# A change to a kernel

A Trainium2 kernel in Tile for eight cores. Each change is traced through the code before it is run; then its result is given, and at the end why.

## The inputs

From the reference program:

~~~python
kernel_name = 'mk_adj_ffn_d2_adj_r2_eb4aef'
~~~

The reference program's inputs, by name, type and shape, before any split over the cores:

~~~text
x: bfloat16 [8192, 128]
adj: bfloat16 [8192, 8192]
L0_gnn_W: bfloat16 [128, 128]
L0_ffn_gate_w: bfloat16 [128, 8]
L0_ffn_gate_b: bfloat16 [8]
L0_ffn_W1: bfloat16 [8, 128, 256]
L0_ffn_b1: bfloat16 [8, 256]
L0_ffn_W2: bfloat16 [8, 256, 128]
L0_ffn_b2: bfloat16 [8, 128]
L1_gnn_weight: bfloat16 [256, 128]
L1_gnn_bias: bfloat16 [128]
L1_ffn_Wg: bfloat16 [128, 8]
L1_ffn_bg: bfloat16 [8]
L1_ffn_W1: bfloat16 [8, 128, 256]
L1_ffn_b1: bfloat16 [8, 256]
L1_ffn_W2: bfloat16 [8, 256, 128]
L1_ffn_b2: bfloat16 [8, 128]
~~~

## The kernel

This version passes the check below.

~~~python
import concourse.bass as bass
import concourse.tile as tile
from concourse import mybir
BF = mybir.dt.bfloat16
F32 = mybir.dt.float32
ALU = mybir.AluOpType
ACTF = mybir.ActivationFunctionType
ET = mybir.EngineType
AXX = mybir.AxisListType.X
GROUPS = [list(range(8))]
P = 128
NT = 8
NR = 8
EPS = 1e-5
AB = 20
STAGES = [(t, 0, 4) for t in range(6)] + [(6, 0, 2), (6, 2, 2), (7, 0, 2), (7, 2, 2)]
def input_shard_spec():
    return {"adj": (("core_a", "core_b", "hbm"), None)}
def kernel(tc, ins, outs):
    nc = tc.nc
    x, adj, out = ins["x"], ins["adj"], outs[0]
    PE, DVE, ACT, POOL = nc.tensor, nc.vector, nc.scalar, nc.gpsimd
    with (
        tc.sbuf_pool(name="const", bufs=1) as cp,
        tc.sbuf_pool(name="keep", bufs=1) as kp,
        tc.psum_pool(name="acc", bufs=2) as accp,
        tc.psum_pool(name="ph", bufs=3) as php,
        tc.psum_pool(name="py", bufs=2) as pyp,
        tc.psum_pool(name="misc", bufs=1) as mp,
        tc.sbuf_pool(name="small", bufs=2) as sp,
        tc.manual_schedule(engines={ET.PE, ET.DVE, ET.Activation, ET.Pool, ET.SP}),
    ):
        adjT = kp.tile([P, NT, 32, P], F32, name="adjT")
        adjv = adjT[:].bitcast(BF).rearrange("p t b (m q) -> p t b m q", q=2)
        xown = kp.tile([P, NT, P], BF, name="xown")
        xcur = kp.tile([P, NT, P], F32, name="xcur")
        xs = kp.tile([P, NR, NT, P], BF, name="xs")
        yall = xs
        ymine = kp.tile([P, NT, P], BF, name="ymine")
        dis = kp.tile([P, NT], F32, name="dis")
        oall = adjT[:, 0, :, :].bitcast(BF).rearrange("p b m -> p (b m)").rearrange(
            "p (r i d) -> p r i d", r=NR, i=NT)
        omine = ymine
        r0 = nc.sync.partition_id() * 1024
        nc.sync.dma_start(out=xown[:].rearrange("p (g q) d -> p g (q d)", q=2),
                          in_=x[bass.ds(r0, 1024), :].rearrange("(g p q) d -> p g (q d)", p=P, q=2))
        idf = cp.tile([P, P], F32, name="idf")
        idb = cp.tile([P, P], BF, name="idb")
        POOL.memset(idf[:], 0.0)
        POOL.affine_select(out=idf[:], in_=idf[:], compare_op=ALU.not_equal, fill=1.0,
                           base=0, pattern=[[-1, P]], channel_multiplier=1)
        mhalf = cp.tile([P, 8], F32, name="mhalf")
        POOL.memset(mhalf[:], -0.5)
        onec = cp.tile([P, 1], BF, name="onec")
        DVE.memset(onec[:], 1.0)
        ones1 = cp.tile([1, P], BF, name="ones1")
        DVE.memset(ones1[:], 1.0)
        def rstd(dst, var):
            n = var.shape[1]
            POOL.tensor_scalar(dst, var, EPS, None, ALU.add)
            POOL.tensor_tensor(dst, dst, mhalf[:, 0:n], ALU.pow)
        def ln_tile(mv, i, src):
            bn_one(mv, i, src)()
        def bn_one(mv, i, src):
            st = sp.tile([P, 6], F32, name="bnst", bufs=4)
            DVE.bn_stats(st[:], src)
            return lambda: DVE.bn_aggr(mv[:, i, :], st[:])
        def ln_pair(mv, i, srcs):
            for f in [bn_one(mv, i + n, srcs[n]) for n in range(2)]:
                f()
            rstd(mv[:, i:i + 2, 1], mv[:, i:i + 2, 1])
        w0T = cp.tile([P, P], BF, name="w0T")
        w1g = cp.tile([P, 2, P], BF, name="w1g")
        biasg = cp.tile([1, P], BF, name="biasg")
        W1_0 = cp.tile([P, 8, 256], BF, name="W1_0")
        W2_0 = cp.tile([P, 8, 256], BF, name="W2_0")
        wv = xs[:, :, 0:4, :].rearrange("p g j d -> p g (j d)")
        W1 = [W1_0[:], wv[:, :, 0:256]]
        W2 = [W2_0[:], wv[:, :, 256:512]]
        GB = [cp.tile([P, 8], F32, name=f"GB_{l}") for l in range(2)]
        B1 = [cp.tile([P, 16], F32, name=f"B1_{l}") for l in range(2)]
        B2 = [cp.tile([8, P], BF, name=f"B2_{l}") for l in range(2)]
        zrow = cp.tile([1, 512], BF, name="zrow")
        names = [("L0_ffn_gate_w", "L0_ffn_gate_b", "L0_ffn_W1", "L0_ffn_b1", "L0_ffn_W2", "L0_ffn_b2"),
                 ("L1_ffn_Wg", "L1_ffn_bg", "L1_ffn_W1", "L1_ffn_b1", "L1_ffn_W2", "L1_ffn_b2")]
        raww = cp.tile([P, P], BF, name="raww")
        rawg = [cp.tile([P, 8], BF, name=f"rawg{l}") for l in range(2)]
        rawgb = [cp.tile([1, 8], BF, name=f"rawgb{l}") for l in range(2)]
        rawb = [cp.tile([16, P], BF, name=f"rawb{l}") for l in range(2)]
        dn = cp.tile([P, NT], F32, name="dn")
        cwd = nc.dram_tensor("cw_rows", [2, 2, 8, 512], BF)
        def small_loads():
            yield raww[:], ins["L0_gnn_W"][:, :]
            yield w1g[:], ins["L1_gnn_weight"].rearrange("(t p) f -> p t f", p=P)
            yield biasg[:], ins["L1_gnn_bias"].rearrange("(o f) -> o f", o=1)
            for l in range(2):
                g, gb, a, b, c, d = names[l]
                yield rawg[l][:], ins[g][:, :]
                yield rawgb[l][:], ins[gb].rearrange("(o f) -> o f", o=1)
                yield rawb[l][:], ins[b].rearrange("e (t p) -> (e t) p", p=P)
                yield B2[l][:], ins[d][:, :]
        smalls = small_loads()
        def load_small(n):
            for _ in range(n):
                nxt = next(smalls, None)
                if nxt is not None:
                    nc.sync.dma_start(out=nxt[0], in_=nxt[1])
        def prep_small():
            pw = php.tile([P, P], BF, name="pw", tag="ph")
            PE.transpose(pw[:, 0:P], raww[:], idb[:])
            ACT.copy(w0T[:], pw[:, 0:P])
            yield
            for l in range(2):
                pg = php.tile([P, 8], F32, name="pg", tag="ph")
                PE.matmul(pg[:], lhsT=ones1[:], rhs=rawgb[l][:], start=True, stop=True)
                ACT.copy(GB[l][:], pg[:])
                yield
                pb = php.tile([P, 16], BF, name="pb", tag="ph")
                PE.transpose(pb[:, 0:16], rawb[l][:], idb[0:16, 0:16])
                ACT.copy(B1[l][:], pb[:, 0:16])
                yield
        def load_weights(l, q):
            q.dma_start(out=W1[l], in_=ins[names[l][2]].rearrange("e d h -> d e h"))
            for t in range(2):
                q.dma_start(out=W2[l][:, :, t * P:(t + 1) * P],
                                  in_=ins[names[l][4]].rearrange("e (t p) d -> t p e d", p=P)[t])
        acc = [accp.tile([P, 512], F32, name=f"acc0_{h}", tag="acc") for h in range(2)]
        with (
            tc.sbuf_pool(name="stage", bufs=4) as stp,
            tc.sbuf_pool(name="pha", bufs=1) as pa,
        ):
            junk = pa.tile([P, 2, AB * 32], BF, name="junk")
            colall = pa.tile([P, len(STAGES), 8], F32, name="colall")
            rsA = pa.tile([P, NT, 4], F32, name="rsA")
            adjr = adj.rearrange("(t u m) (a j) -> t u a m j", u=4, m=32, a=4)
            stages = {}
            def load(t):
                for u in range(4):
                    st = stp.tile([P, 2048], BF, name="st")
                    nc.sync.dma_start(out=st[:], in_=adjr[t, u])
                    stages[t, u] = st
            def flip(t, u):
                st = stages.pop((t, u))
                DVE.transpose(adjT[:, t, :, 32 * u:32 * u + 32],
                              st[:].bitcast(F32).rearrange("p (r b k) -> p b r k", r=2, k=16))
                ACT.activation(junk[:], st[:].rearrange("p (r f) -> p r f", r=2)[:, :, 0:AB * 32],
                               ACTF.Copy, accum_out=rsA[:, t, u:u + 1])
            def slots(s):
                t, u0, nu = STAGES[s]
                return [(4 * t + u, q, xs[:, 4 * (t % 2) + u, 2 * (t // 2) + q, :])
                        for u in range(u0, u0 + nu) for q in range(2)]
            fill = []
            def drain(cols, least=0, h=None):
                least = cols - least
                n = 0
                while n < len(fill) and cols > 0:
                    if h is None or fill[n][2] == h:
                        c, f, _ = fill.pop(n)
                        f()
                        cols -= c
                    else:
                        n += 1
                if cols > least:
                    pw = php.tile([P, 512], F32, name="pwarm", tag="ph")
                while cols > least:
                    PE.matmul(pw[:], lhsT=idb[:], rhs=adjv[:, 0, 0:4, :, 0], start=True, stop=True)
                    cols -= 512
            def old_new(s):
                t, u0, nu = STAGES[s]
                c0, w = 32 * u0, 32 * nu
                def piece(b, q, xsl):
                    def f():
                        PE.matmul(acc[t // 4][:, (t % 4) * P + c0:(t % 4) * P + c0 + w], lhsT=xsl,
                                  rhs=adjv[:, t, b, c0:c0 + w, q], start=False, stop=False)
                    return f
                for j in sorted(scaled):
                    for sl in slots(j):
                        fill.append((w, piece(*sl), t // 4))
            scaled, summed = set(), set()
            def new_k(s):
                t, u0, nu = STAGES[max(summed)]
                end = 32 * (u0 + nu)
                full = t + 1 if end == P else t
                def piece(h, b, q, xsl, last):
                    a, z = 4 * h, min(4 * h + 4, full)
                    part = end if full == t and t // 4 == h else 0
                    def f():
                        if z > a:
                            PE.matmul(acc[h][:, 0:(z - a) * P], lhsT=xsl, rhs=adjv[:, a:z, b, :, q],
                                      start=False, stop=last)
                        if part:
                            o = (t % 4) * P
                            PE.matmul(acc[h][:, o:o + end], lhsT=xsl, rhs=adjv[:, t, b, 0:end, q],
                                      start=False, stop=False)
                    c = max(z - a, 0) * P + part
                    if c:
                        fill.append((c, f, h))
                sl = slots(s)
                for n, (b, q, xsl) in enumerate(sl):
                    for h in range(2):
                        piece(h, b, q, xsl, s == len(STAGES) - 1 and n == len(sl) - 1)
                scaled.add(s)
            ccm = tc.collective(replica_groups=GROUPS, shared_outs=[colall[:], xs[:]], sems=len(STAGES) + 1)
            cc = ccm.__enter__()
            sems = cc.sems
            load(0)
            load(1)
            DVE.memset(zrow[:], 0.0)
            for h in range(2):
                PE.matmul(acc[h][:], lhsT=zrow[:, 0:P], rhs=zrow[:], start=True, stop=False)
            warm = sp.tile([P, 1], F32, name="warm")
            ACT.activation(warm[:], mhalf[:, 0:1], ACTF.Gelu)
            mv0 = sp.tile([P, NT, 2], F32, name="mv0")
            for h in range(2):
                for f in [bn_one(mv0, i, xown[:, i, :]) for i in range(4 * h, 4 * h + 4)]:
                    f()
                rstd(mv0[:, 4 * h:4 * h + 4, 1], mv0[:, 4 * h:4 * h + 4, 1])
            flip(0, 0)
            for i in range(NT):
                DVE.tensor_scalar(ymine[:, i, :], xown[:, i, :], mv0[:, i, 0:1], mv0[:, i, 1:2],
                                  ALU.subtract, ALU.mult)
            incx = cc.remote_dma_broadcast_einops(xs[:], ymine[:], remote_sem=sems[-1],
                                                  repeat="R (g k) t d -> S (R k) g t d", sizes={"g": 8})
            flip(0, 1)
            selw = cp.tile([P, 32], F32, name="selw")
            DVE.tensor_reduce(selw[:], idf[:].rearrange("p (a m) -> p m a", a=4), AXX, ALU.add)
            gsel = cp.tile([P, 8], F32, name="gsel")
            DVE.tensor_reduce(gsel[:].rearrange("p (u q) -> p u q", q=2),
                              idf[:].rearrange("p (u k q) -> p u q k", u=4, q=2), AXX, ALU.add)
            ksel = cp.tile([P, 16], F32, name="ksel")
            DVE.tensor_reduce(ksel[:], idf[:].rearrange("p (u k q) -> p k u q", u=4, q=2),
                              mybir.AxisListType.XY, ALU.add)
            DVE.tensor_copy(idb[:], idf[:])
            pds, pscs, incs = {}, {}, {}
            def ev_sum(s):
                t, u0, nu = STAGES[s]
                a, z = 32 * u0, 32 * (u0 + nu)
                pd = pds[s] = php.tile([P, 1], F32, name="pd", tag="ph")
                for b in range(AB, 32):
                    for q in range(2):
                        PE.matmul(pd[a:z], lhsT=adjv[:, t, b, a:z, q], rhs=onec[:],
                                  start=(b == AB and q == 0), stop=False)
                for u in range(u0, u0 + nu):
                    PE.matmul(pd[32 * u:32 * u + 32], lhsT=selw[:], rhs=rsA[:, t, u:u + 1],
                              start=False, stop=True, tile_position=(0, 32 * u))
                old_new(s)
                summed.add(s)
            def ev_deg(s):
                t, u0, nu = STAGES[s]
                a, z = 32 * u0, 32 * (u0 + nu)
                deg = sp.tile([P, 1], F32, name="deg")
                ACT.copy(deg[a:z], pds[s][a:z])
                POOL.tensor_tensor(dn[a:z, t:t + 1], deg[a:z], mhalf[a:z, 0:1], ALU.pow)
                gd = gds[s] = sp.tile([P, 8], F32, name="gd")
                POOL.tensor_scalar(gd[a:z], gsel[a:z], dn[a:z, t:t + 1], None, ALU.mult)
            gds = {}
            def ev_psc(s):
                t, u0, nu = STAGES[s]
                a, z = 32 * u0, 32 * (u0 + nu)
                psc = pscs[s] = pyp.tile([16, 8], F32, name="psc", tag="py")
                PE.matmul(psc[:, 0:2 * nu], lhsT=ksel[a:z], rhs=gds[s][a:z, 2 * u0:2 * (u0 + nu)], start=True, stop=True)
            def ev_row(s):
                n = 2 * STAGES[s][2]
                row = sp.tile([16, 8], F32, name="row")
                ACT.copy(row[:, 0:n], pscs[s][:, 0:n])
                incs[s] = cc.remote_dma_broadcast_einops(colall[:, s, 0:n], row[:, 0:n], remote_sem=sems[s],
                                                         repeat="R k c -> S (R k) c")
            def ev_wait(s):
                if s == 0:
                    cc.wait_inc(sems[-1], incx, acquire=[xs[:]])
                cc.wait_inc(sems[s], incs[s], acquire=[colall[:, s, 0:2 * STAGES[s][2]]])
            def ev_scale(s):
                for n, (b, q, xsl) in enumerate(slots(s)):
                    c = colall[:, s, n:n + 1]
                    if s < 6 and n >= 6:
                        POOL.tensor_scalar(xsl, xsl, c, None, ALU.mult)
                    else:
                        DVE.tensor_scalar(xsl, xsl, c, None, ALU.mult)
                new_k(s)
            def ev_dis(t):
                h0 = 64 * (t % 2)
                pdis = pyp.tile([P, 2], F32, name="pdis", tag="py")
                for q in range(2):
                    PE.matmul(pdis[h0:h0 + 64, q:q + 1],
                              lhsT=idf[:].rearrange("p (k q) -> p q k", q=2)[:, q, :], rhs=dn[:, t:t + 1],
                              start=True, stop=True)
                ACT.copy(dis[h0:h0 + 64, 2 * (t // 2):2 * (t // 2) + 2], pdis[h0:h0 + 64, :])
            prep = prep_small()
            order = [(t, u) for t in range(NT) for u in range(4)]
            end = {s: 4 * t + u0 + nu - 1 for s, (t, u0, nu) in enumerate(STAGES)}
            LS = len(STAGES) - 1
            for n, (t, u) in enumerate(order):
                if u == 0:
                    if t + 2 < NT:
                        load(t + 2)
                    if t:
                        load_small(3)
                if n >= 2:
                    flip(t, u)
                for s in range(LS, -1, -1):
                    for f, d in ((ev_sum, 0), (ev_deg, 0), (ev_psc, 1), (ev_row, 1), (ev_wait, 3), (ev_scale, 4)):
                        if n == end[s] + d:
                            f(s)
                if u == 3 and t >= 1:
                    ev_dis(t - 1)
                if n >= 21:
                    next(prep, None)
                ends = n in end.values()
                drain((1700 if ends else 2700) if n >= 16 else 2000, 1200 if n >= 12 else 0)
            s = LS
            drain(2000, 0, 0)
            ev_psc(s)
            ev_row(s)
            ev_wait(s - 1)
            ev_scale(s - 1)
            ev_dis(NT - 1)
            load_weights(0, nc.scalar)
            left = 4800
            for h in range(2):
                n = min(left, sum(c for c, _, hh in fill if hh == h))
                drain(n, 0, h)
                left -= n
            ev_wait(s)
            ev_scale(s)
            drain(10 ** 9, 0, 0)
            ccm.__exit__(None, None, None)
        with (
            tc.sbuf_pool(name="hid", bufs=11) as hp,
            tc.sbuf_pool(name="cwb", bufs=4) as cbp,
            tc.sbuf_pool(name="work", bufs=2) as wk,
        ):
            class Half:
                pass
            def run(fs):
                for f in fs:
                    f()
            def unpermute(half, a):
                aggT = wk.tile([P, 512], BF, name="aggT")
                ACT.copy(aggT[:].rearrange("d (g q p) -> d g q p", g=2, q=2),
                         a[half][:].rearrange("d (g p q) -> d g q p", g=2, q=2))
                return aggT
            def norm_in(half, upd):
                S = Half()
                S.half, S.h, S.cb, S.xf, S.weighted = half, {}, {}, [], set()
                S.nd = 4
                mv = sp.tile([P, 4, 2], F32, name="mv")
                def step1(i):
                    upd(i)
                    upd(i + 1)
                def step2(i):
                    ln_pair(mv, i, [xcur[:, half * 4 + i + n, :] for n in range(2)])
                def xf(i, eng):
                    x_ = wk.tile([P, P], F32, name="xf", bufs=4)
                    eng.tensor_scalar(x_[:], xcur[:, half * 4 + i, :], mv[:, i, 0:1], mv[:, i, 1:2],
                                      ALU.subtract, ALU.mult)
                    S.xf.append(x_)
                S.upd = [lambda i=i: step1(i) for i in (0, 2)]
                S.ln = [lambda i=i: step2(i) for i in (0, 2)]
                S.xfs = lambda *engs: [xf(i, e) for i, e in enumerate(engs)]
                return S
            def norm_T(S, now=True):
                pt = php.tile([P, 4, P], F32, name="ptn", tag="ph")
                for i in range(4):
                    PE.transpose(pt[:, i, :], S.xf[i][:], idf[:])
                S.xb = wk.tile([P, 512], BF, name="xnT")
                S.xlo = wk.tile([P, 512], BF, name="xlo", bufs=1)
                ACT.copy(S.xb[:], pt[:].rearrange("p a b -> p (a b)"))
                S.low = lambda: DVE.tensor_tensor(S.xlo[:], pt[:].rearrange("p a b -> p (a b)"), S.xb[:], ALU.subtract)
                if now:
                    S.low()
            def bc(ap):
                return ap.unsqueeze(2).broadcast_to([P, 4, 8])
            def logits(l, S):
                S.pl = mp.tile([P, 4, 8], F32, name="pl", tag="misc")
                for i in range(4):
                    for n, t in enumerate((S.xb, S.xlo)):
                        PE.matmul(S.pl[:, i, :], lhsT=t[:, i * P:(i + 1) * P], rhs=rawg[l][:], start=(n == 0), stop=(n == 1))
            def route1(l, S):
                logits(l, S)
                lg = S.lg = sp.tile([P, 4, 8], F32, name="lg")
                top = sp.tile([P, 4, 8], F32, name="top")
                S.m = sp.tile([P, 4, 8], F32, name="m")
                DVE.tensor_tensor(lg[:], S.pl[:], GB[l][:].unsqueeze(1).broadcast_to([P, 4, 8]), ALU.add)
                for i in range(4):
                    DVE.max(top[:, i, :], lg[:, i, :])
                if l == 0:
                    S.sh = sp.tile([P, 4, 8], F32, name="sh")
                    DVE.tensor_tensor(S.sh[:], lg[:], bc(top[:, :, 0]), ALU.subtract)
                DVE.tensor_tensor(S.m[:], lg[:], bc(top[:, :, 1]), ALU.is_ge)
                S.cw = S.m
                S.cwb = sp.tile([P, 4, 8], BF, name="cwb")
                if l:
                    DVE.tensor_copy(S.cwb[:], S.m[:])
            def route2(S):
                sh, m = S.sh, S.m
                th = sp.tile([P, 4, 8], F32, name="th")
                ex = sp.tile([P, 4, 8], F32, name="ex")
                ssum = sp.tile([P, 4], F32, name="ssum")
                rsum = sp.tile([P, 4], F32, name="rsum")
                S.cw = sp.tile([P, 4, 8], F32, name="cw")
                ACT.activation(th[:], sh[:], ACTF.Tanh, scale=0.5)
                DVE.tensor_scalar(sh[:], th[:], -1.0, 1.0, ALU.mult, ALU.add)
                DVE.reciprocal(sh[:], sh[:])
                DVE.scalar_tensor_tensor(ex[:], th[:], 1.0, sh[:], ALU.add, ALU.mult)
                DVE.tensor_reduce(ssum[:], ex[:], AXX, ALU.add)
                DVE.tensor_tensor(m[:], m[:], ex[:], ALU.mult)
                DVE.reciprocal(rsum[:], ssum[:])
                DVE.tensor_tensor(S.cw[:], m[:], bc(rsum[:]), ALU.mult)
                DVE.tensor_tensor(S.cwb[:], m[:], bc(rsum[:]), ALU.mult)
            def rows(l, S, copy):
                pc = mp.tile([8, 512], BF, name="pc", tag="misc")
                for i in range(4):
                    PE.transpose(pc[:, i * P:(i + 1) * P], S.cwb[:, i, :], idb[:])
                S.cwT = sp.tile([8, 512], BF, name="cwT")
                copy(S.cwT[:], pc[:])
            def spread(l, S):
                nc.sync.dma_start(out=cwd[l, S.half], in_=S.cwT[:])
                for e in range(S.nd, 8, 2):
                    t = cbp.tile([P, 2, 512], BF, name="cb")
                    nc.sync.dma_start(out=t[:], in_=cwd[l, S.half][e:e + 2, :].unsqueeze(0).broadcast_to([P, 2, 512]))
                    S.cb[e], S.cb[e + 1] = t[:, 0, :], t[:, 1, :]
            def mm1(l, S, u, warm):
                e, hh = u // 2, u % 2
                if hh == 0:
                    S.h[e] = hp.tile([P, 2, 512], BF, name="hT")
                ph = php.tile([P, 512], F32, name="ph", tag="ph")
                if warm:
                    PE.matmul(ph[:, 0:256], lhsT=idb[:], rhs=adjv[:, 4:6, 0, :, 0], start=True, stop=True)
                PE.matmul(ph[:], lhsT=W1[l][:, e, hh * P:(hh + 1) * P], rhs=S.xb[:], start=True, stop=True)
                ACT.activation(S.h[e][:, hh, :], ph[:], ACTF.Gelu, bias=B1[l][:, u:u + 1])
            def direct(l, S, e):
                py = pyp.tile([P, 4, P], F32, name="pyd", tag="py")
                for i in range(4):
                    for hh in range(2):
                        PE.matmul(py[:, i, :], lhsT=S.h[e][:, hh, i * P:(i + 1) * P],
                                  rhs=W2[l][:, e, hh * P:(hh + 1) * P], start=(hh == 0), stop=(hh == 1))
                for i in range(4):
                    ii = S.half * 4 + i
                    DVE.scalar_tensor_tensor(xcur[:, ii, :], py[:, i, :], S.cw[:, i, e:e + 1], xcur[:, ii, :],
                                             ALU.mult, ALU.add)
            def weight(S, e, c=slice(0, 2)):
                h = S.h[e]
                DVE.tensor_tensor(h[:, c, :], h[:, c, :], S.cb[e].unsqueeze(1).broadcast_to([P, c.stop - c.start, 512]),
                                  ALU.mult)
            def before(S, e):
                weight(S, e)
                S.weighted.add(e)
            def scaled(l, S, e):
                h = S.h[e]
                cuts = (slice(0, 1), slice(1, 2)) if e == 7 else (slice(0, 2),)
                if e == S.nd:
                    S.py = pyp.tile([P, 4, P], F32, name="py", tag="py")
                    PE.matmul(S.py[:].rearrange("p a b -> p (a b)"), lhsT=zrow[:, 0:P], rhs=zrow[:], start=True, stop=False)
                    for i in range(4):
                        PE.matmul(S.py[:, i, :], lhsT=S.cwT[:, i * P:(i + 1) * P], rhs=B2[l][:], start=False, stop=False)
                for c in cuts:
                    if e not in S.weighted:
                        weight(S, e, c)
                    for i in range(4):
                        for hh in range(c.start, c.stop):
                            PE.matmul(S.py[:, i, :], lhsT=h[:, hh, i * P:(i + 1) * P],
                                      rhs=W2[l][:, e, hh * P:(hh + 1) * P], start=False,
                                      stop=(e == 7 and i == 3 and hh == 1))
            def add_py(S, i, to):
                ii = 4 * S.half + i
                DVE.tensor_tensor(to[:, ii:ii + 2, :], S.py[:, i:i + 2, :], xcur[:, ii:ii + 2, :], ALU.add)
            def expert(l, S, e):
                (direct if e < S.nd else scaled)(l, S, e)
            def layer(l, S0, S1, steps, warm):
                for u in range(34):
                    if u < 32:
                        mm1(l, (S0, S1)[u // 16], u % 16, u in warm)
                    for v, f in steps:
                        if v == u:
                            f()
            def experts(l, S, units):
                return [(u, lambda e=e: expert(l, S, e)) for e, u in enumerate(units)]
            cc0, waits = [], []
            def upd0(half, po):
                def f(i):
                    ii = half * 4 + i
                    DVE.scalar_tensor_tensor(xcur[:, ii, :], po[:, i, :], dis[:, ii:ii + 1], xown[:, ii, :],
                                             ALU.mult, ALU.add)
                return f
            def start0(half, aggT):
                po = pyp.tile([P, 4, P], F32, name="po", tag="py")
                for i in range(4):
                    PE.matmul(po[:, i, :], lhsT=aggT[:, i * P:(i + 1) * P], rhs=w0T[:], start=True, stop=True)
                return norm_in(half, upd0(half, po))
            def open0():
                ccm = tc.collective(replica_groups=GROUPS, shared_outs=[xs[:]], sems=4)
                cc0.extend([ccm, ccm.__enter__()])
            def norm_y(S, i):
                if i == 0:
                    S.mvy = sp.tile([P, 4, 2], F32, name="mvy")
                add_py(S, i, xcur)
                ln_pair(S.mvy, i, [xcur[:, S.half * 4 + i + n, :] for n in range(2)])
            def send_y(S, i):
                i0 = S.half * 4 + i
                for n in range(2):
                    DVE.tensor_scalar(ymine[:, i0 + n, :], xcur[:, i0 + n, :], S.mvy[:, i + n, 0:1],
                                      S.mvy[:, i + n, 1:2], ALU.subtract, ALU.mult)
                cc = cc0[1]
                yv, sem = yall[:, :, i0:i0 + 2, :], cc.sems[i0 // 2]
                inc = cc.remote_dma_broadcast_einops(yv, ymine[:, i0:i0 + 2, :], sizes={"g": 8},
                                                     remote_sem=sem, repeat="R (g k) i d -> S (R k) g i d")
                waits.append(lambda: cc.wait_inc(sem, inc, acquire=[yv]))
            def finish_y(S):
                for f in (norm_y, send_y):
                    for i in (0, 2):
                        f(S, i)
            S0 = start0(0, unpermute(0, acc))
            for a, b in zip(S0.upd, S0.ln):
                a()
                b()
            S0.xfs(DVE, DVE, DVE, DVE)
            drain(5600)
            norm_T(S0)
            drain(1100)
            agg1 = []
            S1 = Half()
            def epi1():
                S1.__dict__.update(start0(1, agg1.pop()).__dict__)
                run(S1.upd)
            def epi1b():
                run(S1.ln)
                S1.xfs(POOL, POOL, POOL, POOL)
            acc1 = [accp.tile([P, 512], F32, name=f"acc1_{h}", tag="acc") for h in range(2)]
            def gnn1(kh, h):
                for jp in (4 * kh, 4 * kh + 2):
                    for g in range(8):
                        for j in (jp, jp + 1):
                            PE.matmul(acc1[h][:], lhsT=yall[:, g, j, :],
                                      rhs=adjv[:, 4 * h:4 * h + 4, 8 * (j // 2) + g, :, j % 2],
                                      start=(kh == 0 and g == 0 and j == 0),
                                      stop=(kh == 1 and g == 7 and j == 7))
                            yield
            first = gnn1(0, 0)
            def begin():
                run(waits)
                del waits[:]
            def some0(n):
                for _ in range(n):
                    next(first, None)
            def turn():
                epi1()
                for e in range(4, 7):
                    before(S0, e)
                    expert(0, S0, e)
                expert(0, S0, 7)
                run(S1.ln)
                norm_y(S0, 0)
                norm_y(S0, 2)
                S1.xfs(DVE, DVE, DVE, DVE)
                open0()
                send_y(S0, 0)
                send_y(S0, 2)
                norm_T(S1)
            S0.nd = 2
            steps = [(u, lambda: drain(650)) for u in range(12)] + [
                (1, lambda: route1(0, S0)),
                (2, lambda: route2(S0)),
                (5, lambda: rows(0, S0, ACT.copy)),
                (5, lambda: spread(0, S0)),
                (12, lambda: (drain(10 ** 9), agg1.append(unpermute(1, acc)))),
            ] + experts(0, S0, [6, 8, 13, 14]) + [
                (15, turn),
                (19, lambda: route1(0, S1)),
                (22, lambda: route2(S1)),
                (25, lambda: rows(0, S1, ACT.copy)),
                (25, lambda: spread(0, S1)),
                (22, begin),
            ] + [(u, lambda: some0(1)) for u in range(22, 32)] + experts(0, S1, [26, 27, 28, 30])
            for e in range(4, 8):
                steps += [(32, lambda: some0(3)), (32, lambda e=e: expert(0, S1, e))]
            steps.append((33, lambda: finish_y(S1)))
            layer(0, S0, S1, steps, ())
            y1T = []
            def own_T(half):
                pt = mp.tile([P, 512], BF, name="pty", tag="misc")
                for i in range(4):
                    PE.transpose(pt[:, i * P:(i + 1) * P], ymine[:, half * 4 + i, :], idb[:])
                yTk = xown[:, 4 * half:4 * half + 4, :].rearrange("p i d -> p (i d)")
                ACT.copy(yTk, pt[:])
                y1T.append(yTk)
            own_T(0)
            some0(100)
            begin()
            cc0[0].__exit__(None, None, None)
            own_T(1)
            for _ in gnn1(0, 1):
                pass
            load_weights(1, nc.sync)
            for _ in gnn1(1, 0):
                pass
            ccm = tc.collective(replica_groups=GROUPS, shared_outs=[adjT[:, 0, :, :]], sems=4)
            cc = ccm.__enter__()
            sems = cc.sems
            ov = out.rearrange("(r g p q) d -> g p r (q d)", r=NR, g=4, q=2)
            def project(half, aggT):
                po = pyp.tile([P, 4, P], F32, name="po", tag="py")
                PE.matmul(po[:], lhsT=ones1[:], rhs=biasg[:].unsqueeze(1).broadcast_to([1, 4, P]), start=True, stop=False)
                for i in range(4):
                    PE.matmul(po[:, i, :], lhsT=y1T[half][:, i * P:(i + 1) * P], rhs=w1g[:, 0, :], start=False, stop=False)
                    PE.matmul(po[:, i, :], lhsT=aggT[:, i * P:(i + 1) * P], rhs=w1g[:, 1, :], start=False, stop=(i == 3))
                def f(i):
                    ii = half * 4 + i
                    DVE.scalar_tensor_tensor(xcur[:, ii, :], po[:, i, :], 0.0, xcur[:, ii, :], ALU.max, ALU.add)
                S = norm_in(half, f)
                for a, b in zip(S.upd, S.ln):
                    a()
                    b()
                return S
            rest = gnn1(1, 1)
            def some(n):
                for _ in range(n):
                    next(rest, None)
            def out_add(S):
                for i in (0, 2):
                    add_py(S, i, ymine)
            def send_out(S):
                w = []
                for i in (0, 2):
                    i0 = S.half * 4 + i
                    o, sem = oall[:, :, i0:i0 + 2, :], sems[i0 // 2]
                    inc = cc.remote_dma_broadcast_einops(o, ymine[:, i0:i0 + 2, :], remote_sem=sem,
                                                         repeat="R p i d -> S p R i d")
                    w.append((o, sem, inc, i0 // 2))
                for o, sem, inc, c in w:
                    cc.wait_inc(sem, inc, acquire=[o])
                    nc.sync.dma_start(out=ov[c], in_=oall[:, :, 2 * c:2 * c + 2, :].rearrange("p r q d -> p r (q d)"))
            aggT = unpermute(0, acc1)
            some(3)
            T0 = project(0, aggT)
            T0.xfs(DVE, DVE, DVE, DVE)
            some(13)
            T0.nd = 0
            norm_T(T0)
            some(5)
            route1(1, T0)
            some(4)
            rows(1, T0, DVE.tensor_copy)
            spread(1, T0)
            some(100)
            agg1.append(unpermute(1, acc1))
            T1 = Half()
            def epi2():
                T1.__dict__.update(project(1, agg1.pop()).__dict__)
                T1.nd = 2
                T1.xfs(DVE, DVE, DVE, DVE)
            steps = [
                (2, epi2),
                (2, lambda: before(T0, 0)),
                (8, lambda: norm_T(T1)),
                (13, lambda: route1(1, T1)),
                (15, lambda: rows(1, T1, DVE.tensor_copy)),
                (15, lambda: spread(1, T1)),
            ] + experts(1, T0, [9, 10, 11, 13, 14, 16, 17, 18]) + [
                (18, lambda: out_add(T0)),
                (20, lambda: send_out(T0)),
            ] + experts(1, T1, [20, 22, 24, 25, 27, 29, 31, 32]) + [(33, lambda: (out_add(T1), send_out(T1)))]
            layer(1, T0, T1, steps, set(range(6)))
            ccm.__exit__(None, None, None)
~~~

## The check

Each version is built for the chip and then run in the instruction-level simulator with its race detector on. The run must end, and the outputs must be finite and agree with the reference within bounds. A version can fail by a data race, a semaphore race, a deadlock, NaN or inf, wrong values, a read of memory that it has not written, or a refusal by the build. The simulator fills memory that was never written with NaN and refuses most reads of bytes that still belong to an earlier tile. Tile gives a tile its slot at its first write; tiles of one tag take their slots in the order in which the code first writes them, while other ready work may be reordered; a deadlock over slots is found when the kernel is built. The race detector takes semaphore waits and drains, with what follows from them, as order. Queue order serves between TensorE's matmuls and transposes, except in the row-tile case below; on another engine it does not order a compute instruction's write after an earlier compute instruction's read, whatever the distance. It also counts as data races, when nothing orders them, two engines on one PSUM bank and 32-partition quadrant, reads included; two matmuls from different row tiles of one tiling mode into one bank and quadrant; and two Pool instructions in which different Q7 cores both read or both write the same 16 partitions, the cores being counted from each operand's start partition. A wait on an engine's compute instruction covers its earlier compute instructions. Most reads of SBUF or PSUM bytes last written under another tensor's name are refused, padding included.

## Change 1, to the kernel above

~~~diff
--- before.py
+++ after.py
@@ -12,7 +12,7 @@
 NT = 8
 NR = 8
 EPS = 1e-5
-AB = 20
+AB = 22
 STAGES = [(t, 0, 4) for t in range(6)] + [(6, 0, 2), (6, 2, 2), (7, 0, 2), (7, 2, 2)]
 def input_shard_spec():
     return {"adj": (("core_a", "core_b", "hbm"), None)}
@@ -650,14 +650,14 @@
                 T1.xfs(DVE, DVE, DVE, DVE)
             steps = [
                 (2, epi2),
-                (2, lambda: before(T0, 0)),
-                (8, lambda: norm_T(T1)),
-                (13, lambda: route1(1, T1)),
-                (15, lambda: rows(1, T1, DVE.tensor_copy)),
-                (15, lambda: spread(1, T1)),
-            ] + experts(1, T0, [9, 10, 11, 13, 14, 16, 17, 18]) + [
-                (18, lambda: out_add(T0)),
-                (20, lambda: send_out(T0)),
-            ] + experts(1, T1, [20, 22, 24, 25, 27, 29, 31, 32]) + [(33, lambda: (out_add(T1), send_out(T1)))]
+                (4, lambda: (before(T0, 0), before(T0, 1))),
+                (9, lambda: norm_T(T1)),
+                (15, lambda: route1(1, T1)),
+                (17, lambda: rows(1, T1, DVE.tensor_copy)),
+                (17, lambda: spread(1, T1)),
+            ] + experts(1, T0, [12, 13, 14, 15, 17, 18, 19, 20]) + [
+                (20, lambda: out_add(T0)),
+                (22, lambda: send_out(T0)),
+            ] + experts(1, T1, [22, 23, 25, 27, 29, 31, 32, 33]) + [(33, lambda: (out_add(T1), send_out(T1)))]
             layer(1, T0, T1, steps, set(range(6)))
             ccm.__exit__(None, None, None)
~~~

### Trace

1. The diff, hunk by hunk.
 - `AB = 20` becomes 22. It touches `junk` (pool `pha`), the ACT row sum into `rsA`, and the block range and start flag of the `pd` matmuls (tag `ph`).
 - The layer-1 steps move. `before(T0, 0)` goes from unit 2 to 4 and `before(T0, 1)` joins it. `norm_T(T1)` goes 8→9, `route1` 13→15, and `rows`/`spread` 15→17. T0 experts go to 12..20, `out_add` to 20, `send_out` to 22, and T1 experts to 22..33. Tags touched: `hT` (11 slots), `cb` (4), `py` (2), `ph` (3), `misc` (1), plus SP queue order.

2. AB: is any adjacency column counted twice or lost? `flip` views fp32 `st` as `(r b k)` with r=2, b=32, k=16, so a block is 16 fp32, or 32 bf16, in each half. ACT sums `[:, :, 0:AB*32]`, which is 704 of 1024 bf16 per half, exactly blocks 0..21. PE takes `range(AB, 32)`, blocks 22..31, with two q each: 20 matmuls. The union is all 32 blocks and the overlap is empty. `start=(b == AB and q == 0)` still fires on the first matmul, at b=22. The `selw` matmuls then add `rsA`.

3. Shapes and space for AB. `junk` is `[P, 2, AB * 32]`, so its 2×704 matches the input view. It goes from 2560 to 2816 bytes, plus 256. The stage scope holds 4×4096 + 2816 + 320 + 128 = 19648 bytes. The later scope holds 11×2048 + 4×2048 + work (2048+2048+2048+1024 = 7168) = 37888 bytes and opens after the first closes, so the peak is set by the later scope and does not move. `junk` is written only by ACT and never read.

4. Availability of h for the early weights. `mm1` writes `S.h[e]` at units 2e and 2e+1, and in `layer` the steps of unit u come after `mm1(u)`. At unit 4, h[0] (units 0, 1) and h[1] (units 2, 3) have both halves written. `S.cb[0]` and `S.cb[1]` are the two halves of the first tile from `spread(1, T0)`, with `T0.nd = 0` set before it. `before` adds 0 and 1 to `S.weighted`; `scaled` tests `if e not in S.weighted`, so neither is multiplied twice. DVE writes h after ACT's Gelu; Tile tracks that dependency through the tile.

5. T0 experts at 12, 13, 14, 15, 17, 18, 19, 20. The last halves are ready at 1, 3, 5, 7, 9, 11, 13, 15. Each expert comes later than its h. e=0 opens `T0.py` with zero and bias matmuls at 12, before any accumulation. e=7 is at 20; the steps at 20 run in list order, and the T0 experts precede `(20, out_add(T0))`, so the sum is complete in program order before `add_py` reads it. `send_out` at 22 follows.

6. T1 chain. `epi2` at 2 makes `T1.xf`; `norm_T(T1)` at 9 transposes it and writes `T1.xb`. The first `mm1` using T1 is u=16, so the write comes first. `route1` at 15 needs `xb` and `xlo`: both written at 9 (`S.low()` runs, `now=True`). `rows` at 17 reads `cwb` copied at 15; `spread` at 17 reads `cwT` made in the previous entry.

7. T1 experts at 22, 23, 25, 27, 29, 31, 32, 33. h is complete at 17, 19, 21, 23, 25, 27, 29, 31. e0 and e1 are direct (`T1.nd = 2`) and use `S.cw = S.m`, set at 15. e2 at 25 reads `cwT` and `cb[2]` from 17. e7 at 33 stands in the list before the last `(out_add(T1), send_out(T1))`, and `layer` runs to u=33, so no step is skipped.

8. Does `cb` deadlock? T0 fills all four slots with e pairs 01, 23, 45, 67. T1 wants three at unit 17. The first takes the 01 slot, whose weights were issued at 4. The second takes the 23 slot: weights 2 and 3 at 14 and 15. The third takes the 45 slot: weight 4 at 17, listed after `spread`, and weight 5 at 18. So SP's third load waits for a DVE instruction coded later. Does that instruction wait on SP in turn? `weight(T0, 5)` needs h[5] and `cb[5]`, loaded before the layer. T0's experts 4 and 5 on PE need `T0.py` and `W2`, already present; DVE work between needs nothing from the blocked load. `cb` e4 of T1 (second load) and e6 (third) are first read at 29 and 32. The chain runs one way, so SP is released after unit 18, and T0's output DMAs queue behind it at 22.

9. `hT`, 11 slots. Layer 0's 16 tiles are all consumed before layer 1's last experts matter: layer-1 tile k takes the slot of global tile k+5. For k ≤ 10 these are layer-0 tiles. Tile 11 (T1 e3, u=22) needs T0 h[0], read by expert 0 at 12. Tiles 12, 13, 14 (u=24, 26, 28) need experts at 13, 14, 15. Tile 15 (u=30) needs T0 h[4], expert at 17. Every release is coded ahead of the write that needs it.

10. `py`, two slots, in order: T0 `po`, T1 `po` (2), `T0.py` (12), `pyd` e0 (22), `pyd` e1 (23), `T1.py` (25). `T0.py` takes T0's `po`, already read. `pyd` e0 takes T1's `po`, read by the updates in `epi2`. `pyd` e1 takes `T0.py`, read by `out_add` at 20. `T1.py` takes `pyd` e0, read by DVE at 22. A T1 expert before unit 20 would have been the hazard; there is none.

11. `misc`, one slot: T0's `pc` is copied before the layer; T1's `pl` at 15 is read by the DVE add there; T1's `pc` comes at 17. `ptn` at 9 shares `ph` with the `mm1` tiles; its readers are `ACT.copy` and `S.low`, both issued at 9. `xlo` has one buffer: T0's logits matmuls precede the layer, so their release is ahead of unit 9. `xf` (four) is released by `norm_T(T0)`.

12. Communication. `send_out(T0)` moves later; its semaphores are still `sems[i0 // 2]`, 0 and 1 for T0, 2 and 3 for T1, one transfer each. The warm matmuls read `adjv[:, 4:6, ...]`, apart from `oall` in `adjT[:, 0]`. On every core the order is the same, so no core waits for a send coded behind its own wait. Which queue carries `wait_inc` is not printed; the order relative to the T1 experts at the same unit keeps the shape `send_out`, then expert 0.

13. Weighing. No new operand kind appears: `before(T0, 1)` is the same DVE multiply that `scaled` would issue. The riskiest item is the third `cb` load of T1, which waits on later-coded weights; it closes because `weight(T0, 5)` needs only T0's already loaded tiles. The AB split covers all blocks once. The forecast is that the version passes.

Verdict before the run: it passes the check (chance of passing: 95 in 100).

### Result

The version passed the check.

## Why change 1 passed

A near version read memory that it had not written, or went out of bounds:

~~~text
concourse.bass_interp.WorkerFailure: Worker process crashed during simulation: 1 (exit code 1), 2 (exit code 1), 3 (exit code 1), 4 (exit code 1), 5 (exit code 1), 6 (exit code 1), 7 (exit code 1), 8 (exit code 1)
Worker 1 raised RuntimeError: Attempt to read data for sbuf tensor hT_2045 (id: 215) accessed memory that's potentially conflicting with
- hT_1429 (line 425, id: 147)
(The other workers' errors are in this exception's `raised`, and on stderr.)
~~~

From that version to this one:

~~~diff
--- before.py
+++ after.py
@@ -13,5 +13,5 @@
 NR = 8
 EPS = 1e-5
-AB = 20
+AB = 22
 STAGES = [(t, 0, 4) for t in range(6)] + [(6, 0, 2), (6, 2, 2), (7, 0, 2), (7, 2, 2)]
 def input_shard_spec():
@@ -651,5 +651,5 @@
             steps = [
                 (2, epi2),
-                (2, lambda: (before(T0, 0), before(T0, 1))),
+                (4, lambda: (before(T0, 0), before(T0, 1))),
                 (9, lambda: norm_T(T1)),
                 (15, lambda: route1(1, T1)),
~~~

The fragile place is `(4, lambda: (before(T0, 0), before(T0, 1)))`. `before` calls `weight` with its default `c=slice(0, 2)`, so it reads both halves of `S.h[e]`. `mm1` allocates `S.h[e]` at an even unit and writes half 0 there; half 1 follows at the next unit. In `layer`, the steps of a unit come after its `mm1`. Tile 1 is therefore whole once the `mm1` of unit 3 has run; the steps of unit 3 would already do, and the change uses unit 4.

The near version placed both calls at unit 2, where h[0] is whole (units 0 and 1) but h[1] has only its first half. Its run stopped on reading `hT_2045` over bytes "potentially conflicting with" `hT_1429`, an earlier tile of the same tag. The message does not name the experts, but of the two lines that differ only the unit of `before` touches `hT`, and at unit 2 only h[1] of T0 is unfinished; the earlier tile is one of layer 0, since h[0] is still in use. The check's refusal of reads from bytes still held by an earlier tile decides it; `mm1` and `layer` supply the order. Unit 4 removes the read. `AB` plays no part in it: 22 blocks go to ACT and 10 to PE, covering 32 once.

On a chip such a read would have multiplied stale bytes, and ACT's later write of half 1 would have replaced the product while `S.weighted` barred a second multiply (not run).

The trace in hindsight. The forecast was right. Step 4 decided it: at unit 4 both halves of h[0] and h[1] are written, from units 0 to 3. Step 10 has a false close: "A T1 expert before unit 20 would have been the hazard". By its own slot order `pyd` e0 takes T1's `po` slot, read out in `epi2`; only `pyd` e1 takes `T0.py`, whose last read is at 20. Step 12 left open where `wait_inc` queues; by default it executes nothing, and later accesses to the acquired buffers wait. The pass settles the `cb` and `hT` slot doubts for the build and simulator.

To carry over. When moving an early use of a tile that is filled over several loop units, count the unit of its last partial write and check that the use, with its full slice, comes after it.
